# A change to a kernel

A Trainium2 kernel in raw Bass for eight cores. Each change is traced through the code before it is run; then its result is given, and at the end why.

## The inputs

From the reference program:

~~~python
kernel_name = 'mk_seq_postln_d1_jaxref_1024_76fb9e'
def setup_inputs(seed: int = 0):
    np.random.seed(seed)
    _w = jnp.asarray
    def _L0_attn_setup():
        import jax, jax.numpy as jnp
        import numpy as np
        N_HEADS = 16
        ROPE_BASE = 10000.0
        def _rope_tables(seq_len, d_head, dtype):
            inv_freq = 1.0 / ROPE_BASE ** (jnp.arange(0, d_head, 2, dtype=jnp.float32) / d_head)
            t = jnp.arange(seq_len, dtype=jnp.float32)
            freqs = t[:, None] * inv_freq[None, :]
            return (jnp.cos(freqs).astype(dtype), jnp.sin(freqs).astype(dtype))
        def _apply_rope(x, cos, sin):
            half = x.shape[-1] // 2
            x1, x2 = (x[..., :half], x[..., half:])
            return jnp.concatenate([x1 * cos - x2 * sin, x2 * cos + x1 * sin], axis=-1)
        key = jax.random.key(seed)
        k1, k2, k3 = jax.random.split(key, 3)
        d_model = 1024
        x = jax.random.normal(k1, (2, 2048, d_model), dtype=jnp.float32)
        w_qkv = jax.random.normal(k2, (d_model, 3 * d_model), dtype=jnp.float32) * d_model ** (-0.5)
        w_out = jax.random.normal(k3, (d_model, d_model), dtype=jnp.float32) * d_model ** (-0.5)
        return {'x': x, 'w_qkv': w_qkv, 'w_out': w_out}
    _L0_attn_in = _L0_attn_setup()
    def _L0_ffn_setup():
        import jax, jax.numpy as jnp
        import numpy as np
        HIDDEN = 1024
        INNER = 4096
        def _weight_quant(w):
            scale = 1.0 / jnp.clip(jnp.mean(jnp.abs(w)), 1e-05)
            wq = jnp.clip(jnp.round(w * scale), -1.0, 1.0) / scale
            return w + jax.lax.stop_gradient(wq - w)
        def _act_quant(x):
            scale = 127.0 / jnp.clip(jnp.max(jnp.abs(x), axis=-1, keepdims=True), 1e-05)
            xq = jnp.clip(jnp.round(x * scale), -128.0, 127.0) / scale
            return x + jax.lax.stop_gradient(xq - x)
        def _bitlinear(x, w):
            return jnp.einsum('bsi,oi->bso', _act_quant(x), _weight_quant(w))
        key = jax.random.key(seed)
        k0, k1, k2, k3 = jax.random.split(key, 4)
        x = jax.random.normal(k0, (4, 2048, HIDDEN), dtype=jnp.float32)
        w_gate = jax.random.normal(k1, (INNER, HIDDEN), dtype=jnp.float32) / np.sqrt(HIDDEN)
        w_up = jax.random.normal(k2, (INNER, HIDDEN), dtype=jnp.float32) / np.sqrt(HIDDEN)
        w_down = jax.random.normal(k3, (HIDDEN, INNER), dtype=jnp.float32) / np.sqrt(INNER)
        return {'x': x, 'w_gate': w_gate, 'w_up': w_up, 'w_down': w_down}
    _L0_ffn_in = _L0_ffn_setup()
    _d = {
        "L0_attn_x": _L0_attn_in["x"],
        "L0_attn_w_qkv": _L0_attn_in["w_qkv"],
        "L0_attn_w_out": _L0_attn_in["w_out"],
        "L0_ffn_w_gate": _L0_ffn_in["w_gate"],
        "L0_ffn_w_up": _L0_ffn_in["w_up"],
        "L0_ffn_w_down": _L0_ffn_in["w_down"],
    }
    _x0 = _d["L0_attn_x"]
    _d["L0_attn_x"] = jax.random.normal(jax.random.fold_in(jax.random.key(seed), 1), (8, 2048, 1024), dtype=_x0.dtype)
    del _x0
    return _d
~~~

## The kernel

This version passes the check below. Parts that the changes do not touch are left out, as marked.

~~~python
import contextlib
import numpy as np
import ml_dtypes
import concourse.bass as bass
import concourse.mybir as mybir
from concourse.bass_utils import run_bass_kernel_spmd
F32 = mybir.dt.float32
F16 = mybir.dt.float16
BF16 = mybir.dt.bfloat16
FP8 = mybir.dt.float8e4
AF = mybir.ActivationFunctionType
ALU = mybir.AluOpType
AXX = mybir.AxisListType.X
S = 2048
D = 1024
H = 16
DH = 64
NP = 8
INNER = 4096
NT = 16
NW = INNER * D
CSTAB = 25.0
UN = 2048
# ... lines 24 to 28 left out
RND16 = 1536.0
F8_STEP = 2.0 ** -9
# ... lines 31 to 34 left out
class Lane:
# ... lines 36 to 41 left out
    def need(self, after):
        want = []
        for tok in after:
            if tok is None:
                continue
            sem, val = tok
            if self.seen.get(sem.name, 0) >= val:
                continue
            self.seen[sem.name] = val
            want = [w for w in want if w[0].name != sem.name] + [tok]
        return want
    def do(self, fn, *after):
        self.n += 1
        self.q.append((fn, self.need(after), self.sem, 1))
        return (self.sem, self.n)
    def quiet(self, fn, *after):
        self.q.append((fn, self.need(after), None, 0))
    def dma(self, slot, out, in_, *after):
        slot.n += 16
        self.q.append((lambda e: e.dma_start(out=out, in_=in_),
                       self.need(after), slot.sem, 16))
        return (slot.sem, slot.n)
    def turn(self, slot, out, in_, *after):
        slot.n += 16
        self.q.append((lambda e: e.dma_start_transpose(out=out, in_=in_),
                       self.need(after), slot.sem, 16))
        return (slot.sem, slot.n)
    def emit(self, eng):
        for fn, want, sem, k in self.q:
            last = None
            if self.embed and want:
                last = want[-1]
                want = want[:-1]
            for s, v in want:
                eng.wait_ge(s, v)
            ins = fn(eng)
            if last is not None:
                ins.wait_op(last[0], last[1], "sem-ge")
            if sem is not None:
                ins.then_inc(sem, k)
class Slot:
# ... lines 83 to 85 left out
    def tok(self):
        return (self.sem, self.n)
def build_program():
    nc = bass.Bass("TRN2", target_bir_lowering=False)
    d_x = nc.dram_tensor("x", [S, D], F32, kind="ExternalInput").ap()
    d_xu = nc.dram_tensor("xu", [8, 128, UN], F32, kind="ExternalInput").ap()
    d_wqk = nc.dram_tensor("wqk", [8, 128, UN], F32, kind="ExternalInput").ap()
    d_wv = nc.dram_tensor("wv", [4, 128, UN], F32, kind="ExternalInput").ap()
    d_wo = nc.dram_tensor("wo", [4, 128, UN], F32, kind="ExternalInput").ap()
    d_wg = nc.dram_tensor("wg", [16, 128, UN], F32, kind="ExternalInput").ap()
    d_wu = nc.dram_tensor("wu", [16, 128, UN], F32, kind="ExternalInput").ap()
    d_wd = nc.dram_tensor("wd", [16, 128, UN], F32, kind="ExternalInput").ap()
    d_cst = nc.dram_tensor("cst", [128, NCST], F32, kind="ExternalInput").ap()
    d_pos = nc.dram_tensor("pos", [128, 512], F32, kind="ExternalInput").ap()
# ... lines 100 to 108 stand in the diff
        def sem(name):
            return es.enter_context(nc.semaphore(name))
        pe = Lane(sem("pe"), False)
        act = Lane(sem("act"), True)
        dve = Lane(sem("dve"), True)
        pool = Lane(sem("pool"), True)
        sp = Lane(sem("sp"), False)
        def slots(name, n):
            return [Slot(sem(f"{name}{i}")) for i in range(n)]
        place = {"n": 0}
        def at(name, off, shape, dt):
            place["n"] += 1
            size = int(np.prod(shape[1:])) * mybir.dt.size(dt)
            assert SB0 + off + size <= SBEND, (off, shape)
            t = nc.alloc_sbuf_tensor_at(f"{name}_{place['n']}", [shape[0], int(np.prod(shape[1:]))],
                                        dt, offset=SB0 + off)
            v = t[:]
            if len(shape) == 3:
                v = v.rearrange("p (a b) -> p a b", a=shape[1])
            if len(shape) == 4:
                v = v.rearrange("p (a b c) -> p a b c", a=shape[1], b=shape[2])
            return v
        K = 1024
        cst = at("cst", 0, [128, NCST], F32)
        ones = at("ones", 320, [128, 128], F32)
# ... lines 134 to 139 stand in the diff
        o_xT = O
        o_V = o_xT + 32 * K
        o_QK = o_V + 32 * K
        o_cs = o_QK + 24 * K
        o_E = o_cs + 8 * K
        o_LR = o_E + 10 * K
        o_ao = o_LR + 8 * K
        o_wqk = o_ao + 2 * K
        o_swp = o_wqk + 8 * K
        o_pb = o_swp + 8 * K
        o_ring = o_pb + 16 * K
        xT = at("xT", o_xT, [128, 8, S], BF16)
        V = at("V", o_V, [128, NT, H * DH], BF16)
        QK = [[at("QK", o_QK + (2 * b + w) * 4 * K, [128, S], BF16) for w in range(2)] for b in range(3)]
        cosT = at("cosT", o_cs, [128, S], BF16)
        sinT = at("sinT", o_cs + 4 * K, [128, S], BF16)
        E = [at("E", o_E + i * 2 * K, [128, 2, 512], BF16) for i in range(5)]
        Lb = [at("Lb", o_LR + i * 2 * K, [128, 512], F32) for i in range(2)]
        Rb = [at("Rb", o_LR + (2 + i) * 2 * K, [128, 512], F32) for i in range(2)]
        ao = [at("ao", o_ao + i * K, [128, 512], BF16) for i in range(2)]
        wqk = [at("wqk", o_wqk + i * 4 * K, [128, 8, 256], BF16) for i in range(2)]
        swp = [at("swp", o_swp + i * 4 * K, [128, S], BF16) for i in range(2)]
        wv = at("wv", o_pb, [128, 8, 1024], BF16)
        cmp_ = [at("cmp", o_pb + i * 4 * K, [128, UN], FP8) for i in range(2)]
        f8o = [at("f8o", o_pb + 8 * K + i * 2 * K, [128, UN], FP8) for i in range(4)]
        NR = 7
        ring = [at("ring", o_ring + i * 8 * K, [128, UN], F32) for i in range(NR)]
        tb = [at("tb", o_E + i * 2 * K, [128, 512], F32) for i in range(8)]
        tbb = [at("tbb", o_E + (16 + i) * K, [128, 512], BF16) for i in range(3)]
        TG = at("TG", o_xT, [128, 8, 4096], FP8)
        TD = at("TD", o_V, [128, 32, 1024], FP8)
        TU = at("TU", o_ring, [128, 8, 4096], FP8)
        wo = at("wo", o_wqk, [128, 8, 1024], BF16)
        h = at("h", o_QK, [128, 8, 512], F32)
        y2 = [at("y2", o_QK + 16 * K, [128, 1024], F32)]
        xqT = [at("xqT", o_cs + i * 2 * K, [128, 8, 128], BF16) for i in range(2)]
# ... lines 176 to 188 stand in the diff
        AV = [banks(f"av_{i}") for i in range(2)]
        SU = banks("su")
        PJ = banks("pj")
        G = [SC[0][:, i * 512:(i + 1) * 512] for i in range(2)]
        U = [SC[1][:, i * 512:(i + 1) * 512] for i in range(2)]
        DN = AV
        OP = PJ
        def c_(i):
            return cst[:, i:i + 1]
        for i, v in enumerate(CONST_VALS):
            nc.const_aps.register(F32, v, c_(3 + i))
        s_c = slots("sc", 4)
        t_cst = sp.dma(s_c[0], cst, d_cst)
        t_pos = sp.dma(s_c[1], tb[0], d_pos)
        t_one = sp.dma(s_c[3], ones, d_ones)
        s_ring = slots("rg", NR)
        free = [None] * NR
        pend = []
        def load(src, i):
            t = sp.dma(s_ring[i], ring[i], src, free[i])
            pend.append((i, t))
        def take():
            return pend.pop(0)
        src = [d_wqk[0], d_xu[0], d_xu[1]] + [d_wv[i] for i in range(4)]
        src += [d_xu[i] for i in range(2, 8)]
        kinds = ["qk", "x", "x"] + ["v"] * 4 + ["x"] * 6
        wsrc = [d_wg, d_wu, d_wd]
        NK = 4
        bg = []
        for m in range(3):
# ... lines 219 to 226 stand in the diff
        rest = bg[npre:]
        per = -(-len(rest) // 7)
        for c in range(7):
            if c + 2 < 8:
                k = next(k for k in range(len(rest)) if rest[k][0] != "B" or rest[k][2] < 16 - NK)
                seq += rest[:k] + [("qk", c + 2)]
                seq += rest[k:per]
# ... lines 234 to 249 stand in the diff
                load(allsrc[nload["n"]], i)
                nload["n"] += 1
        for i in range(NR):
            top_up(i)
        f_hi, f_lo = c_(0), c_(1)
        a1 = dve.do(lambda e: e.tensor_scalar(tb[1], tb[0], f_hi, 0.0, ALU.mult, ALU.add), t_cst, t_pos)
        a2 = dve.do(lambda e: e.scalar_tensor_tensor(tb[2], tb[0], f_lo, tb[1], ALU.mult, ALU.add), a1)
        a3 = dve.do(lambda e: e.tensor_scalar(tb[3], tb[2], INV2PI, RND32, ALU.mult, ALU.add), a2)
        a4 = dve.do(lambda e: e.tensor_scalar(tb[4], tb[3], -RND32, 0.0, ALU.add, ALU.add), a3)
        a5 = dve.do(lambda e: e.scalar_tensor_tensor(tb[5], tb[4], -TPI_HI, tb[2], ALU.mult, ALU.add), a4)
        a6 = dve.do(lambda e: e.scalar_tensor_tensor(tb[6], tb[4], -TPI_LO, tb[5], ALU.mult, ALU.add), a5)
        a7 = dve.do(lambda e: e.tensor_scalar(tb[7], tb[6], PI_CL, -PI_CL, ALU.min, ALU.max), a6)
        b1 = act.do(lambda e: e.activation(tbb[0], tb[7], AF.Sin), a7)
        b2 = act.do(lambda e: e.activation(tbb[1], tb[7], AF.Sin, scale=-1.0), a7)
        b3 = act.do(lambda e: e.activation(tb[1], tb[7], AF.Sin, scale=0.5), a7)
        a8 = dve.do(lambda e: e.tensor_tensor(tb[3], tb[1], tb[1], ALU.mult), b3)
        a9 = dve.do(lambda e: e.tensor_scalar(tbb[2], tb[3], -2.0, 1.0, ALU.mult, ALU.add), a8)
        s_t = slots("tb", 2)
        for k, tk in ((1, b2), (0, b1), (2, a9)):
            for q in range(4):
                pool.dma(s_t[0], d_tab[k][:, q * 512:(q + 1) * 512],
                         tbb[k][q * 32:(q + 1) * 32, :], tk)
        tt = s_t[0].tok()
        for b in range(4):
            pool.dma(s_t[1], cosT[b * 32:(b + 1) * 32, :], d_tab[2], tt)
            pool.dma(s_t[1], sinT[b * 32:(b + 1) * 32, :], d_tab[0 if b % 2 else 1], tt)
        t_tab = s_t[1].tok()
# ... lines 277 to 291 left out
        wqk_free = [None, None]
# ... lines 293 to 297 left out
        for kd in kinds:
            i, tk = take()
            if kd == "qk":
                t_wqk[0] = cast(wqk[0], i, tk)
            elif kd == "x":
                nb, hf = nx // 2, nx % 2
                nx += 1
                t_x[(nb, hf)] = cast(xT[:, hf * 4:hf * 4 + 4, nb * 512:(nb + 1) * 512], i, tk)
            else:
                n, hf = nv // 2, nv % 2
# ... lines 308 to 311 left out
        swp_free = [None] * 2
        qk_free = [None] * 3
        t_rope = {}
        fill = []
        def proj_group(c, w, nb, bk="pj"):
            B = PJ if bk == "pj" else SU
            out = []
            for kc in range(8):
                def one(kc=kc):
                    toks = []
                    if kc == 0:
                        while c not in t_wqk:
                            bg_item()
                        toks = [t_wqk[c], t_x[(nb, 0)], t_x[(nb, 1)], pj_free[bk]]
                    cuts = ((0, 128),) if c == 0 else ((0, 64), (64, 128))
                    for a, z in cuts:
                        fn = lambda e, a=a, z=z: e.matmul(
# ... lines 329 to 336 left out
                    dst = QK[c % 3][w][:, nb * 512:(nb + 1) * 512]
# ... lines 338 to 345 left out
        def rope(c, w, t2):
            X, W = QK[c % 3][w], swp[w]
# ... lines 348 to 361 left out
        def later(n, fn):
            todo.append((clock["n"] + n, fn))
# ... lines 364 to 380 left out
        def run_thr():
            while thr_due:
                m = thr_due.pop(0)
                if t_thr[m] is None:
                    thresholds(m)
        hold = {}
        t_wo = []
        t_thr = [None] * 3
        f8n = {"n": 0}
        s_f8 = slots("f8", 4)
        f8tok = [None] * 4
        cmp_free = [None, None]
        t_tern = [[], [], []]
        t_wvdone = {}
        def bg_item():
            u = seq.pop(0)
            i, tk = hold.pop((u[1], u[2])) if kept(u) else take()
            if u[0] == "qk":
                c = u[1]
                t_wqk[c] = dve.do(lambda e: e.tensor_copy(wqk[c % 2],
                                  ring[i].rearrange("p (a b) -> p a b", a=8)), tk, wqk_free[c % 2])
# ... lines 402 to 420 stand in the diff
                    later(2, lambda: top_up(i))
                if n == 15:
                    later(3, lambda: thr_due.append(m))
                return
            while t_thr[m] is None:
                if len(fill) % 8 == 0:
                    if m not in thr_due:
                        thr_due.append(m)
                    run_thr()
                else:
                    fill.pop(0)()
# ... lines 432 to 434 left out
            rs = wsc[:, m * 4:m * 4 + 1]
            t1 = dve.do(lambda e: e.tensor_scalar(cmp_[k], ring[i], rs, F8_STEP, ALU.mult, ALU.min, saturate=False),
                        tk, t_thr[m], cmp_free[k], t_wvdone["t"])
            t2 = dve.do(lambda e: e.tensor_scalar(f8o[k4], cmp_[k], -F8_STEP, 1.0 / F8_STEP,
                                                  ALU.max, ALU.mult, saturate=False),
                        t1, f8tok[k4])
            cmp_free[k] = t2
            free[i] = t2
            slot = s_f8[k4]
            f8tok[k4] = (slot.sem, slot.n + 16)
            t_tern[m].append(f8tok[k4])
            def store():
# ... lines 447 to 464 left out
        for nb in range(4):
# ... lines 466 to 469 left out
            for hf in range(2):
                for tq in range(4 * nb, 4 * nb + 4):
                    b = vn % 4
                    vn += 1
                    for kc in range(8):
                        fn = lambda e, kc=kc, b=b, tq=tq, hf=hf: e.matmul(
# ... lines 476 to 484 left out
                    dst = V[:, tq, hf * 512:(hf + 1) * 512]
                    sv = VB[b]
                    vb_free[b] = act.do(lambda e, dst=dst, sv=sv: e.activation(dst, sv, AF.Copy), t)
                    t_V[(tq, hf)] = vb_free[b]
# ... lines 489 to 495 left out
        SC = [t.rearrange("p (a b) -> p a b", a=2) for t in SC]
        LAG = 3
        NE = 5
        steps = [(c, j, kc) for c in range(NP) for j in range(4) for kc in range(4 * j + 4)]
        nstep = len(steps)
        t_exp = {}
        t_av = {}
        t_E = {}
        av_free = [None, None]
        su_free = pj_free["su"]
        r_free = [None, None]
        s_ao = slots("ao", 2)
        s_aop = slots("aop", 2)
        ao_last = [None, None]
        ao_tok = {}
        nfill = 0.0
# ... lines 512 to 518 stand in the diff
            c, j, kc = steps[s]
            r = kc - 4 * j
            lo = 128 * r if r > 0 else 0
            Q, Kt = QK[c % 3]
            out = SC[s % 2]
            toks = [t_rope[(c, 0)], t_rope[(c, 1)], t_exp.get(s - 2)]
            if s < 2:
                toks += [vb_free[2 * s], vb_free[2 * s + 1]]
            for hh in range(2):
                p0 = hh * 64
                fn = lambda e, p0=p0, hh=hh: e.matmul(
                    out[:, hh, lo:512], Kt[p0:p0 + 64, kc * 128:(kc + 1) * 128],
                    Q[p0:p0 + 64, j * 512 + lo:(j + 1) * 512], start=True, stop=True)
                if hh == 0:
                    pe.quiet(fn, *toks)
                else:
                    t = pe.do(fn)
            Et = E[s % NE]
            more = [t_av.get(s - NE)]
            if s < NE:
                more += [t_tabw]
            t2 = act.do(lambda e: e.activation(Et[:, :, lo:512], out[:, :, lo:512], AF.Exp,
                                               bias=c_(4), scale=0.125), t, *more)
            t_exp[s] = t2
# ... lines 543 to 548 left out
        def attend(s):
            c, j, kc = steps[s]
# ... lines 551 to 554 left out
            for what in range(2):
                for hh in range(2):
                    dst = (AV[n % 2], SU)[what][hh * 64:(hh + 1) * 64, lo:512]
                    w = (V[:, kc, (2 * c + hh) * 64:(2 * c + hh + 1) * 64], onesb)[what]
                    fn = lambda e, hh=hh, w=w, dst=dst: e.matmul(dst, w, E[s % NE][:, hh, lo:512],
                                                                 start=st_, stop=sp_)
                    toks = []
                    if what == 0 and hh == 0:
                        toks = [t_E[s], t_V[(kc, c // 4)], t_onb]
                        if kc == 0:
                            toks += [av_free[n % 2]]
                    if what == 1 and hh == 0 and kc == 0:
                        toks = [su_free]
                    if what == 1 and hh == 1:
                        t_av[s] = pe.do(fn)
                    else:
                        pe.quiet(fn, *toks)
            if sp_:
                finish_block(c, j, n, t_av[s])
        def finish_block(c, j, n, t):
# ... lines 575 to 577 left out
            e1 = act.do(lambda e: e.activation(Lb[p], SU, AF.Ln), t, *more)
            su_free = e1
            e2 = act.do(lambda e: e.activation(Rb[p], Lb[p], AF.Exp, scale=-1.0), e1, r_free[p])
            def norm():
                o = ao[p]
                n2 = dve.do(lambda e: e.tensor_tensor(o, AV[p], Rb[p], ALU.mult), e2, ao_last[p], *more)
                r_free[p] = n2
                av_free[p] = n2
# ... lines 586 to 600 stand in the diff
        aot_free = [None, None]
        xt_free = [None, None]
        t_in = {}
        def load_tile(t):
            p = t % 2
            q, sl = (sp, s_in) if t > 1 else (pool, s_inp)
            a = q.dma(sl[p], aot[p], d_aor.rearrange("c p s -> p c s")[:, :, t * 128:(t + 1) * 128],
                      aot_free[p], *[ao_tok[(c, t // 4)] for c in range(NP)])
            b = q.dma(sl[2 + p], xt[p], d_x[t * 128:(t + 1) * 128, :], xt_free[p])
            t_in[t] = (a, b)
        op_free = None
        s_xr = Slot(sem("xr"))
        s_hr = slots("hr", 4)
        xraw_free = [None]
        hraw_free = [None] * 4
        t_xraw = {}
        t_hraw = {}
        g_free = [None, None]
        u_free = [None, None]
        dn_free = [None, None]
        sg_free = [None, None]
        h_free = [None] * 8
# ... lines 623 to 629 stand in the diff
            return st[:, k:k + 1]
        def cols(t, i, n):
            k = (t % 5) * 36 + i
            return st[:, k:k + n]
        tk1 = {}
        t_y1 = {}
        t_xq = {}
        t_xqT = {}
# ... lines 638 to 651 stand in the diff
                    pe.quiet(fn, t_in[t][0], *t_wo, op_free)
                elif c < 7:
# ... lines 654 to 662 stand in the diff
                aot_free[p] = tm
                xt_free[p] = a
# ... lines 665 to 676 stand in the diff
            g = dve.do(lambda e: e.reciprocal(col(t, 18), col(t, 17)), f)
            dve.do(lambda e: e.tensor_tensor(col(t, 19), col(t, 17), gmean, ALU.mult))
# ... lines 679 to 684 stand in the diff
            xq_free = t_xraw[t] = sp.turn(s_xr, xraw, xq[0], t_xq[t], xraw_free[0])
        def xtrans(t):
            o = xqT[t % 2].rearrange("p a b -> p (a b)")
            t_xqT[t] = dve.do(lambda e: e.tensor_scalar(o, xraw.rearrange("p a b -> p (a b)"), -RND16, None, ALU.add),
                              t_xraw[t], xqT_free[t % 2])
            xraw_free[0] = t_xqT[t]
        def gateup(t, n):
            b = n % 2
            x_ = xqT[t % 2]
            for dst, W, wt in ((G[b], TG, t_w[0][n // 2]), (U[b], TU, t_w[1][n // 2])):
                fr = g_free[b] if dst is G[b] else u_free[b]
                for kc in range(8):
                    fn = lambda e, kc=kc, dst=dst, W=W: e.matmul(
# ... lines 698 to 704 stand in the diff
                        tm = pe.do(fn)
                if W is TG:
                    a = act.do(lambda e: e.activation(sg[b], G[b], AF.Silu, scale=col(t, 19)),
                               tm, t_hs[t], sg_free[b])
                    g_free[b] = a
                else:
                    if n == 7:
                        xqT_free[t % 2] = tm
                    c = dve.do(lambda e: e.tensor_tensor(h[:, n, :], U[b], sg[b], ALU.mult),
                               tm, a, h_free[n])
                    u_free[b] = c
                    sg_free[b] = c
                    t_h2[n] = dve.do(lambda e: e.tensor_reduce(col(t, 21 + n), h[:, n, :], AXX, ALU.max,
                                                               apply_absolute_value=True), c)
        def hquant(t):
            a = dve.do(lambda e: e.tensor_reduce(col(t, 29), cols(t, 21, 8), AXX, ALU.max), t_h2[7])
            b = dve.do(lambda e: e.tensor_scalar(col(t, 30), col(t, 29), col(t, 20), 1e-5,
                                                 ALU.mult, ALU.max), a, t_hs[t])
# ... lines 723 to 729 stand in the diff
                                                             bias=c_(6), scale=col(t, 32)),
# ... lines 731 to 799 stand in the diff
                c, j, kc = steps[s]
                if j == 0 and kc == 0:
                    while not all((c, w) in t_rope for w in range(2)):
                        if fill and len(fill) > 64 * (NP - 1 - c):
                            fill.pop(0)()
                        tick()
                    if c > 0:
# ... lines 807 to 809 left out
                while fill and nfill >= 1:
                    if s == skip:
                        break
                    nfill -= 1
                    fill.pop(0)()
                    if len(fill) % 8 == 0:
                        skip = s + 1
                        break
                if len(fill) % 8 == 0:
                    run_thr()
# ... lines 820 to 826 stand in the diff
                bgdone -= 1
# ... lines 828 to 860 stand in the diff
            sp.emit(e)
            for sl in s_out:
                if sl.n:
                    e.wait_ge(sl.sem, sl.n)
        @block.tensor
        def _(e):
# ... lines 867 to 877 left out
def _units(w, cols):
    kk, nn = w.shape
    per = UN // cols
    a = w.reshape(kk // 128 // per, per, 128, nn // cols, cols)
    a = a.transpose(3, 0, 2, 1, 4).reshape(-1, 128, UN)
    return np.ascontiguousarray(a)
def kernel(L0_attn_x, L0_attn_w_qkv, L0_attn_w_out, L0_ffn_w_gate, L0_ffn_w_up,
# ... lines 885 to 901 left out
    fr = np.tile(if64, 4)
# ... lines 903 to 921 left out
~~~

## The check

Each version is built for the chip and then run in the instruction-level simulator with its race detector on. The run must end, and the outputs must be finite and agree with the reference within bounds. A version can fail by a data race, a semaphore race, a deadlock, NaN or inf, wrong values, a read of memory that it has not written, or a refusal by the build. The simulator fills memory that was never written with NaN and refuses most reads of bytes that still belong to an earlier tile.

## Change 1, to the kernel above

~~~diff
--- before.py
+++ after.py
@@ -100,9 +100,10 @@
     d_ones = nc.dram_tensor("ones", [128, 128], F32, kind="ExternalInput").ap()
     d_out = nc.dram_tensor("out", [S, D], F32, kind="ExternalOutput").ap()
     d_tern = [nc.dram_tensor(f"tern{m}", [128, 16 * UN], FP8, kind="Internal").ap()
-              for m in range(3)]
+              for m in range(2)]
     d_aor = nc.dram_tensor("aor", [NP, 128, S], BF16, kind="Internal").ap()
-    d_rcp = nc.dram_tensor("rcp", [NP * 4, 1024], F32, kind="Internal").ap()
+    d_hq = nc.dram_tensor("hqs", [NT, 128, INNER], F16, kind="Internal").ap()
+    d_y1 = nc.dram_tensor("y1s", [NT, 128, D], F32, kind="Internal").ap()
     d_tab = nc.dram_tensor("tab", [3, 32, S], BF16, kind="Internal").ap()
     es = contextlib.ExitStack()
     with es:
@@ -134,6 +135,8 @@
         part = at("part", 832, [128, 3, 16], F32)
         wsc = at("wsc", 1024, [128, 16], F32)
         tiny = at("tiny", 1088, [128, 64], F32)
+        dsc = at("dsc", 64, [128, NT], F32)
+        st2 = at("st2", 128, [128, 40], F32)
         st = at("st", 1344, [128, 180], F32)
         onesb = at("onesb", 2080, [128, 64], BF16)
         O = 2208
@@ -176,13 +179,16 @@
         sg = [at("sg", o_cs + 4 * K + i * K, [128, 512], BF16) for i in range(2)]
         hq = at("hq", o_E, [128, 8, 512], F16)
         hqT = at("hqT", o_LR, [128, 32, 128], BF16)
-        y1 = [at("y1", o_pb + i * 4 * K, [128, 1024], F32) for i in range(4)]
+        y1 = [at("y1", o_pb + i * 4 * K, [128, 1024], F32) for i in range(2)]
+        yr = [at("yr", o_pb + (2 + i) * 4 * K, [128, 1024], F32) for i in range(2)]
         o_tail = o_ring + 32 * K
         xt = [at("xt", o_tail + i * 8 * K, [128, 1024], F32) for i in range(2)]
         aot = [at("aot", o_tail + 4 * K + i * 8 * K, [128, 8, 128], BF16) for i in range(2)]
         xq = [at("xq", o_tail + 6 * K, [128, 1024], F16)]
         xraw = at("xraw", o_tail + 14 * K, [128, 8, 128], F16)
         hraw = at("hraw", o_tail + 16 * K, [128, 32, 128], F16)
+        dstg = [at("dstg", o_tail + 16 * K, [128, UN], F32), at("dstg", o_LR, [128, UN], F32)]
+        dcmp = [at("dcmp", o_QK + 16 * K + i * 2 * K, [128, UN], FP8) for i in range(2)]
         def banks(name, n=1):
             return es.enter_context(nc.psum_tensor(name, [128, n * 512], F32))[:]
         SC = [banks(f"sc_{i}", 2) for i in range(2)]
@@ -219,8 +225,8 @@
             bg += [("A", m, i) for i in range(NK if m else 0, 16)]
             if m < 2:
                 bg += [("A", m + 1, i) for i in range(NK)]
-            bg += [("B", m, i) for i in range(16 - NK, 16)]
-            bg += [("B", m, i) for i in range(16 - NK)]
+                bg += [("B", m, i) for i in range(16 - NK, 16)]
+                bg += [("B", m, i) for i in range(16 - NK)]
         seq = [("qk", 1)]
         npre = 15
         seq += bg[:npre]
@@ -234,16 +240,14 @@
                 rest = rest[per:]
             else:
                 seq += rest
-        seq += [("wo", i) for i in range(4)]
         def kept(u):
             return u[0] == "B" and u[2] >= 16 - NK
         def src_of(u):
             if u[0] == "qk":
                 return d_wqk[u[1]]
-            if u[0] == "wo":
-                return d_wo[u[1]]
             return wsrc[u[1]][u[2]]
         allsrc = list(src) + [src_of(u) for u in seq if not kept(u)]
+        allsrc += [d_wo[i] for i in range(4)]
         nload = {"n": 0}
         def top_up(i):
             if nload["n"] < len(allsrc):
@@ -402,19 +406,12 @@
                 free[i] = t_wqk[c]
                 later(2, lambda: top_up(i))
                 return
-            if u[0] == "wo":
-                q = u[1]
-                t_wo.append(dve.do(lambda e: e.tensor_copy(wo[:, 2 * q:2 * q + 2, :],
-                                   ring[i].rearrange("p (a b) -> p a b", a=2)),
-                                   tk, *wqk_free, *swp_free))
-                free[i] = t_wo[-1]
-                return
             kind, m, n = u
             if kind == "A":
                 t = dve.do(lambda e: e.tensor_reduce(part[:, m, n:n + 1], ring[i], AXX, ALU.add,
                                                      apply_absolute_value=True), tk)
                 t_part[m] = t
-                if n >= 16 - NK:
+                if n >= 16 - NK and m < 2:
                     hold[(m, n)] = (i, t)
                 else:
                     free[i] = t
@@ -512,7 +509,7 @@
         for c in range(1, NP):
             fill += pair_proj(c)
         bgdone = 0.0
-        bgrate = (len(seq) - 4) / float(nstep - 41)
+        bgrate = len(seq) / float(nstep - 58)
         blk = {"n": 0}
         t_lastsc = None
         def scores(s):
@@ -586,15 +583,15 @@
                 def store():
                     q, sl = (sp, s_ao) if c < NP - 1 else (pool, s_aop)
                     ao_tok[(c, j)] = ao_last[p] = q.dma(sl[p], d_aor[c][:, j * 512:(j + 1) * 512], o, n2)
-                later(2 if c < NP - 1 else 4, store)
-            later(4, norm)
-        s_w = slots("w2", 12)
-        t_w = [[], [], []]
+                later(2, store)
+            later(4 if c < NP - 1 else 2, norm)
+        s_w = slots("w2", 8)
+        t_w = [[None] * 4, [None] * 4]
         def load_w(m, dst, cells, q, *after):
             n = cells // 4
-            t_w[m].append(sp.dma(s_w[4 * m + q], dst[:, n * q:n * (q + 1), :],
+            t_w[m][q] = sp.dma(s_w[4 * m + q], dst[:, n * q:n * (q + 1), :],
                                  d_tern[m][:, q * 8192:(q + 1) * 8192].rearrange(
-                                     "p (a b) -> p a b", a=n), *after, *t_tern[m]))
+                                     "p (a b) -> p a b", a=n), *after, *t_tern[m])
         s_in = slots("in", 4)
         s_inp = slots("inp", 4)
         s_out = slots("ot", 2)
@@ -623,7 +620,15 @@
         hq_free = [None] * 8
         xq_free = None
         xqT_free = [None, None]
-        y1_free = [[], [], [], []]
+        y1_free = [[], []]
+        yr_free = [None, None]
+        s_y1 = slots("y1", 2)
+        s_yr = slots("yr", 2)
+        s_hs = slots("hs", 4)
+        t_y1s = {}
+        t_yr = {}
+        t_hs_ = {}
+        LAGD = 4
         gmean, umean, dmean = wsc[:, 2:3], wsc[:, 6:7], wsc[:, 10:11]
         def col(t, i):
             k = (t % 5) * 36 + i
@@ -638,14 +643,18 @@
         t_hq = {}
         t_hqT = {}
         t_h2 = {}
+        bank_free = {}
+        def cols2(t, i, n):
+            k = (t % 2) * 20 + i
+            return st2[:, k:k + n]
         t_stat = {}
         t_dn = {}
         t_hs = {}
-        def outproj(t, hf):
+        def outproj(t, hf, cs=range(8)):
             nonlocal op_free
             p = t % 2
-            y = y1[t % 4]
-            for c in range(8):
+            y = y1[p]
+            for c in cs:
                 fn = lambda e, c=c: e.matmul(OP, aot[p][:, c, :], wo[:, c, hf * 512:(hf + 1) * 512],
                                              start=(c == 0), stop=(c == 7))
                 if c == 0:
@@ -654,9 +663,11 @@
                     pe.quiet(fn)
                 else:
                     tm = pe.do(fn)
+            if cs[-1] < 7:
+                return
             a = dve.do(lambda e: e.tensor_tensor(y[:, hf * 512:(hf + 1) * 512], OP,
                                                  xt[p][:, hf * 512:(hf + 1) * 512], ALU.add),
-                       tm, t_in[t][1], *y1_free[t % 4])
+                       tm, t_in[t][1], *y1_free[p])
             op_free = a
             b = dve.do(lambda e: e.bn_stats(cols(t, 6 * hf, 6), y[:, hf * 512:(hf + 1) * 512]), a)
             if hf == 1:
@@ -665,12 +676,16 @@
                 if t + 2 < NT:
                     load_tile(t + 2)
                 tk1[t] = dve.do(lambda e: e.bn_aggr(cols(t, 12, 2), cols(t, 0, 12)), b)
-        def norm1(t):
-            y = y1[t % 4]
-            a = act.do(lambda e: e.activation(col(t, 14), col(t, 13), AF.Sqrt, bias=c_(5)), tk1[t])
-            b = dve.do(lambda e: e.reciprocal(col(t, 15), col(t, 14)), a)
+        def norm1(t, early=False):
+            y = y1[t % 2]
+            if early:
+                a = act.do(lambda e: e.activation(col(t, 14), col(t, 13), AF.Ln, bias=c_(5)), tk1[t])
+                b = act.do(lambda e: e.activation(col(t, 15), col(t, 14), AF.Exp, scale=-0.5), a)
+            else:
+                a = act.do(lambda e: e.activation(col(t, 14), col(t, 13), AF.Sqrt, bias=c_(5)), tk1[t])
+                b = dve.do(lambda e: e.reciprocal(col(t, 15), col(t, 14)), a)
             c = dve.do(lambda e: e.tensor_scalar(y, y, col(t, 12), col(t, 15), ALU.subtract, ALU.mult), b)
-            t_y1[t] = c
+            t_y1s[t] = sp.dma(s_y1[t % 2], d_y1[t], y, c)
             d = dve.do(lambda e: e.tensor_reduce(col(t, 16), y, AXX, ALU.max, apply_absolute_value=True), c)
             f = dve.do(lambda e: e.tensor_scalar(col(t, 17), col(t, 16), 1e-5, 1.0 / 127.0,
                                                  ALU.max, ALU.mult), d)
@@ -679,6 +694,7 @@
             t_hs[t] = dve.do(lambda e: e.tensor_tensor(col(t, 20), col(t, 17), umean, ALU.mult))
             t_xq[t] = act.do(lambda e: e.activation(xq[0], y, AF.Identity, bias=c_(6), scale=col(t, 18)),
                              g, xq_free)
+            y1_free[t % 2] = [t_y1s[t], t_xq[t]]
             xturn(t)
         def xturn(t):
             nonlocal xq_free
@@ -698,7 +714,7 @@
                         dst, x_[:, kc, :], W[:, n, kc * 512:(kc + 1) * 512],
                         start=(kc == 0), stop=(kc == 7))
                     if kc == 0:
-                        pe.quiet(fn, t_xqT[t], wt, fr, *(end1 if t == 0 else ()))
+                        pe.quiet(fn, t_xqT[t], wt, fr)
                     elif kc < 7:
                         pe.quiet(fn)
                     else:
@@ -723,7 +739,7 @@
             c = dve.do(lambda e: e.reciprocal(col(t, 31), col(t, 30)), b)
             d = dve.do(lambda e: e.tensor_scalar(col(t, 32), col(t, 31), col(t, 20), 127.0,
                                                  ALU.mult, ALU.mult), c)
-            dve.do(lambda e: e.tensor_scalar(col(t, 33), col(t, 30), dmean, 1.0 / 127.0,
+            dve.do(lambda e: e.tensor_scalar(dsc[:, t:t + 1], col(t, 30), dmean, 1.0 / 127.0,
                                              ALU.mult, ALU.mult))
             for n in range(8):
                 t_hq[n] = act.do(lambda e, n=n: e.activation(hq[:, n, :], h[:, n, :], AF.Identity,
@@ -731,69 +747,138 @@
                                  d, hq_free[n])
                 h_free[n] = t_hq[n]
                 if n % 2 == 1:
-                    hturn(n // 2)
-        def hturn(g):
-            t_hraw[g] = sp.turn(s_hr[g], hraw[:, g * 8:(g + 1) * 8, :],
-                                hq[:, 2 * g:2 * g + 2, :].rearrange("p a b -> p (a b)"),
-                                t_hq[2 * g + 1], hraw_free[g])
-            hq_free[2 * g] = hq_free[2 * g + 1] = t_hraw[g]
-        def htrans(g):
+                    g = n // 2
+                    t_hs_[(t, g)] = sp.dma(s_hs[g], d_hq[t][:, g * 1024:(g + 1) * 1024],
+                                           hq[:, 2 * g:2 * g + 2, :].rearrange("p a b -> p (a b)"), t_hq[n])
+                    hq_free[n - 1] = hq_free[n] = t_hs_[(t, g)]
+        def hturn(t, g):
+            t_hraw[g] = sp.turn(s_hr[g], hraw[:, g * 8:(g + 1) * 8, :], d_hq[t][:, g * 1024:(g + 1) * 1024],
+                                t_hs_[(t, g)], hraw_free[g])
+        def yload(t):
+            t_yr[t] = sp.dma(s_yr[t % 2], yr[t % 2], d_y1[t], t_y1s[t], yr_free[t % 2])
+        def htrans(t, g):
             o = hqT[:, g * 8:(g + 1) * 8, :].rearrange("p a b -> p (a b)")
             r = hraw[:, g * 8:(g + 1) * 8, :].rearrange("p a b -> p (a b)")
-            t_hqT[g] = dve.do(lambda e: e.tensor_scalar(o, r, -RND16, None, ALU.add), t_hraw[g], t_dn.get("last"))
+            t_hqT[g] = dve.do(lambda e: e.tensor_scalar(o, r, -RND16, None, ALU.add), t_hraw[g], t_dn.get(g))
             hraw_free[g] = t_hqT[g]
-        def down(t):
-            for kc in range(32):
-                for hf in range(2):
-                    fn = lambda e, kc=kc, hf=hf: e.matmul(
-                        DN[hf], hqT[:, kc, :], TD[:, kc, hf * 512:(hf + 1) * 512],
-                        start=(kc == 0), stop=(kc == 31))
-                    if kc == 31 and hf == 1:
-                        tm = pe.do(fn)
-                    else:
-                        pe.quiet(fn, *([t_hqT[kc // 8], t_w[2][kc // 8], dn_free[hf]] if kc % 8 == 0 else ()))
-            t_dn["last"] = tm
-            y = y1[t % 4]
+            if t + 1 < NT:
+                hturn(t + 1, g)
+        def down(t, banks_, last=False):
+            order = [(kc, hf) for kc in range(32) for hf in range(2)]
+            if last:
+                order = [(kc, hf) for hf in range(2) for kc in range(32)]
+            tm = [None, None]
+            for kc, hf in order:
+                fn = lambda e, kc=kc, hf=hf: e.matmul(
+                    banks_[hf], hqT[:, kc, :], TD[:, kc, hf * 512:(hf + 1) * 512],
+                    start=(kc == 0), stop=(kc == 31))
+                toks = []
+                if kc % 8 == 0:
+                    toks = [t_hqT[kc // 8], bank_free.get(id(banks_[hf]))]
+                if kc % 2 == 0:
+                    toks.append(t_td[kc // 2])
+                if kc % 8 == 7 and (hf == 1 or kc == 31):
+                    want = pe.need(toks)
+                    assert not want
+                    t_ = pe.do(fn)
+                    if hf == 1:
+                        t_dn[kc // 8] = t_
+                    if kc == 31:
+                        tm[hf] = t_
+                else:
+                    pe.quiet(fn, *toks)
+            return tm
+        def evac(t, banks_, tm):
+            y = yr[t % 2]
             o = y2[0]
             for hf in range(2):
                 sl = slice(hf * 512, (hf + 1) * 512)
                 a = dve.do(lambda e, sl=sl, hf=hf: e.scalar_tensor_tensor(
-                    o[:, sl], DN[hf], col(t, 33), y[:, sl], ALU.mult, ALU.add),
-                    tm, t_y1[t], s_out[0].tok())
-                dn_free[hf] = a
-                b = dve.do(lambda e, sl=sl, hf=hf: e.bn_stats(cols(t, 6 * hf, 6), o[:, sl]), a)
-            y1_free[t % 4] = [a]
-            t_stat[t] = dve.do(lambda e: e.bn_aggr(cols(t, 12, 2), cols(t, 0, 12)), b)
+                    o[:, sl], banks_[hf], dsc[:, t:t + 1], y[:, sl], ALU.mult, ALU.add),
+                    tm[hf], t_yr[t], s_out[0].tok())
+                bank_free[id(banks_[hf])] = a
+                b = dve.do(lambda e, sl=sl, hf=hf: e.bn_stats(cols2(t, 6 * hf, 6), o[:, sl]), a)
+            yr_free[t % 2] = a
+            t_stat[t] = dve.do(lambda e: e.bn_aggr(cols2(t, 12, 2), cols2(t, 0, 12)), b)
         def norm2(t):
             o = y2[0]
-            a = act.do(lambda e: e.activation(col(t, 14), col(t, 13), AF.Sqrt, bias=c_(5)), t_stat[t])
-            b = dve.do(lambda e: e.reciprocal(col(t, 15), col(t, 14)), a)
-            c = dve.do(lambda e: e.tensor_scalar(o, o, col(t, 12), col(t, 15), ALU.subtract, ALU.mult), b)
-            sp.dma(s_out[0], d_out[t * 128:(t + 1) * 128, :], o, c)
-        stage = {"n": 0}
+            a = act.do(lambda e: e.activation(cols2(t, 14, 1), cols2(t, 13, 1), AF.Sqrt, bias=c_(5)), t_stat[t])
+            b = dve.do(lambda e: e.reciprocal(cols2(t, 15, 1), cols2(t, 14, 1)), a)
+            for hf in range(2):
+                sl = slice(hf * 512, (hf + 1) * 512)
+                c = dve.do(lambda e, sl=sl: e.tensor_scalar(o[:, sl], o[:, sl], cols2(t, 12, 1), cols2(t, 15, 1),
+                                                            ALU.subtract, ALU.mult), b)
+                sp.dma(s_out[0], d_out[t * 128:(t + 1) * 128, sl], o[:, sl], c)
+        s_ds = slots("ds", 2)
+        t_ds = {}
+        ds_free = [None, None]
+        dcmp_free = [None, None]
+        t_td = {}
+        t_op = {}
+        def dload(i):
+            t_ds[i] = sp.dma(s_ds[i % 2], dstg[i % 2], d_wd[i], ds_free[i % 2])
+        def dunit(i, step):
+            k = i % 2
+            if step == 0:
+                rs = wsc[:, 8:9]
+                t_op[i] = dve.do(lambda e: e.tensor_scalar(dcmp[k], dstg[k], rs, F8_STEP, ALU.mult, ALU.min,
+                                                           saturate=False), t_ds[i], t_thr[2], dcmp_free[k])
+                ds_free[k] = t_op[i]
+                if i + 2 < 16:
+                    dload(i + 2)
+            else:
+                o = TD[:, 2 * i:2 * i + 2, :].rearrange("p a b -> p (a b)")
+                t_td[i] = dcmp_free[k] = dve.do(lambda e: e.tensor_scalar(o, dcmp[k], -F8_STEP, 1.0 / F8_STEP,
+                                                                          ALU.max, ALU.mult, saturate=False),
+                                                t_op[i], end1[0])
+        stage = {"tg": 0, "tu": 0, "wo": 0, "in": 0}
+        wo_in = []
+        def tu(q):
+            load_w(1, TU, 8, q, free[q])
+        def put_wo(q):
+            i, tk = wo_in[q]
+            t_wo.append(dve.do(lambda e: e.tensor_copy(wo[:, 2 * q:2 * q + 2, :],
+                                                       ring[i].rearrange("p (a b) -> p a b", a=2)),
+                               tk, *wqk_free, *swp_free))
+            free[i] = t_wo[-1]
+            if i < 4:
+                tu(i)
         def last_pair(s):
             nonlocal op_free, xq_free
-            if stage["n"] == 0 and not fill:
-                stage["n"] = 1
+            if not stage["tg"] and not fill:
+                stage["tg"] = 1
                 for q in range(4):
-                    later(1 + 6 * q, lambda q=q: load_w(0, TG, 8, q, wqk_free[(NP - 1) % 2]))
-            if stage["n"] == 1 and not seq:
-                stage["n"] = 2
+                    later(1 + 4 * q, lambda q=q: load_w(0, TG, 8, q, wqk_free[(NP - 1) % 2]))
+            if not stage["tu"] and not seq and t_thr[2] is not None:
+                stage["tu"] = 1
+                wo_in.extend(take() for q in range(4))
+                held = [i for i, tk in wo_in]
+                for n, q in enumerate(q for q in range(4) if q not in held):
+                    later(2 + 3 * n, lambda q=q: tu(q))
+            if stage["tu"] and not stage["wo"] and all((NP - 1, w) in t_rope for w in range(2)):
+                stage["wo"] = 1
                 for q in range(4):
-                    load_w(1, TU, 8, q, *free[0:4])
+                    later(1 + q, lambda q=q: put_wo(q))
+            if stage["wo"] and not stage["in"] and len(t_wo) == 4 and (NP - 1, 0) in ao_tok:
+                stage["in"] = 1
                 xt_free[:] = [free[4], free[5]]
                 aot_free[:] = [free[4], free[5]]
                 xq_free = free[4]
                 xraw_free[0] = free[5]
-                hraw_free[:] = [free[6]] * 4
-                y1_free[:] = [[cmp_free[0]], [cmp_free[1]], [f8tok[0], f8tok[1]], [f8tok[2], f8tok[3]]]
+                ds_free[0] = free[6]
+                y1_free[:] = [[cmp_free[0]], [cmp_free[1]]]
+                yr_free[:] = [None, None]
                 op_free = pj_free["pj"]
-            if stage["n"] == 2 and (NP - 1, 0) in ao_tok:
-                stage["n"] = 3
                 load_tile(0)
                 load_tile(1)
-                for i in range(4):
-                    later(9 + 2 * i, lambda i=i: outproj(i // 2, i % 2))
+                n = 8
+                for t in range(2):
+                    for hf in range(2):
+                        for a in range(2):
+                            later(n, lambda t=t, hf=hf, a=a: outproj(t, hf, range(4 * a, 4 * a + 4)))
+                            n += 1
+                    later(n, lambda t=t: norm1(t, True))
+                later(n + 8, lambda: xtrans(0))
         skip = -1
         for s in range(nstep + LAG):
             if s < nstep:
@@ -820,7 +905,7 @@
             if s >= LAG:
                 attend(s - LAG)
             tick()
-            if s < nstep and c >= NP - 2:
+            if c >= NP - 2:
                 last_pair(s)
             bgdone += bgrate
             while seq and bgdone >= 1:
@@ -828,33 +913,60 @@
                 bg_item()
         end1 = [(pe.sem, pe.n), (act.sem, act.n)]
         flush()
-        dn_free[:] = av_free
-        norm1(0)
-        xtrans(0)
-        norm1(1)
-        for q in range(4):
-            load_w(2, TD, 32, q, *end1)
-        for t in range(NT + 1):
-            if t + 2 < NT:
-                outproj(t + 2, 0)
-            for n in range(8):
-                if t < NT:
+        assert 0 in t_xqT and 1 in t_xq
+        ds_free[1] = r_free[1]
+        g_free[:] = [t_exp[nstep - 2]] * 2
+        u_free[:] = [t_exp[nstep - 1]] * 2
+        bank_free[id(DN[0])], bank_free[id(DN[1])] = av_free
+        dload(0)
+        dload(1)
+        for t in range(NT + LAGD):
+            td = t - LAGD
+            if t < NT:
+                if t + 2 < NT:
+                    outproj(t + 2, 0)
+                if t == LAGD - 1:
+                    pass
+                if td >= 0:
+                    yload(td)
+                for n in range(8):
                     gateup(t, n)
-                if n == 1 and t + 2 < NT:
-                    outproj(t + 2, 1)
-                if t >= 1 and n % 2 == 0:
-                    htrans(n // 2)
-                if n == 3 and t >= 2:
-                    norm2(t - 2)
-                if n == 7 and t + 1 < NT:
-                    xtrans(t + 1)
-                if n == 7 and t + 2 < NT:
-                    norm1(t + 2)
-            if t < NT:
+                    if t < LAGD:
+                        dunit(4 * t + n // 2, n % 2)
+                    if n == 1 and t + 2 < NT:
+                        outproj(t + 2, 1)
+                    if td >= 0 and n % 2 == 0:
+                        htrans(td, n // 2)
+                    if n == 3 and td >= 1:
+                        norm2(td - 1)
+                    if n == 7 and t + 1 < NT:
+                        xtrans(t + 1)
+                    if n == 7 and t + 2 < NT:
+                        norm1(t + 2)
+                if t == LAGD - 1:
+                    for g in range(4):
+                        hraw_free[g] = t_op[14]
+                        hturn(0, g)
                 hquant(t)
-            if t >= 1:
-                down(t - 1)
-        norm2(NT - 1)
+                if td >= 0:
+                    tm = down(td, DN)
+                    if t + 1 < NT:
+                        evac(td, DN, tm)
+                    else:
+                        held = (td, DN, tm)
+            else:
+                B = DN if (t - NT) % 2 else G
+                if t == NT:
+                    bank_free[id(G[0])], bank_free[id(G[1])] = g_free
+                yload(td)
+                for g in range(4):
+                    htrans(td, g)
+                tm = down(td, B, td == NT - 1)
+                evac(*held)
+                norm2(held[0])
+                held = (td, B, tm)
+        evac(*held)
+        norm2(held[0])
         block = es.enter_context(nc.Block())
         @block.sync
         def _(e):
~~~

### Trace

1. Hunks in order.
 - `d_tern` drops to two tensors, `d_rcp` goes, and `d_hq` and `d_y1` arrive, one slab per tile.
 - `dsc` sits at bytes 64..128 and `st2` at 128..288.
 - `y1` becomes two buffers and `yr` takes the other two. `dstg[0]` overlays `hraw` (ring 6), `dstg[1]` overlays `o_LR`, and `dcmp` overlays `y2`.
 - `bg` loses the B units of m=2. `wo` leaves `seq` and its loads go at the end of `allsrc`.
 - A units of m=2 are no longer held, and `bgrate` changes.
 - The `norm` and `store` delays change. `t_w` is indexed by quarter, with eight semaphores.
 - `outproj` can be issued in halves over `c`. `norm1` gets an `early` form and stores y1 to DRAM.
 - `gateup` loses its `end1` wait. hq goes through DRAM, and `down`, `evac` and `norm2` are rewritten with lag 4.
 - `dunit` ternarises w_down on the spot. `last_pair` is restaged, and tiles 0 and 1 are normalised inside the attention loop.

2. Small tables. `ones` starts at 320 and `st2` ends at 128+160=288, so those two do not meet. `cst` starts at 0 with NCST columns. NCST is left out, so whether it stays within 16 columns is not decided here.

3. Does the background queue still drain? m=0 gives 16+4+16=36 units, m=1 gives 12+4+16=32, m=2 gives 12: 80 in all. Less 15 leaves 65, so `per` is 10. Six slices of ten leave five for the `else`. `next(...)` always finds a unit, since at least 15 remain each time. With 7 `qk` units `seq` holds 87 when it is built, and `bgrate` divides what is left of it by 320-58, so it empties near step 262. The four wo loads are the last in `allsrc` and enter the ring as A units of m=2 free their slots. `wo_in.extend(take() ...)` waits for `t_thr[2] is not None`, after `later(3, ...)`, by which time those loads are pending.

4. TU over ring slots 0..3. Quarter q is 2*4096 fp8 bytes, 8 KiB, exactly slot q. A slot without wo is loaded after its last `free[q]`. A slot with wo is loaded from `put_wo` after `free[i] = t_wo[-1]`. `t_w[m][q]` is therefore filled for all q before `gateup`.

5. Is `yr_free[:] = [None, None]` safe, when `yr` lies on `f8o`? The stores of `f8o` are the tokens in `t_tern[1]`, and `load_w` on the same SP queue waits `*t_tern[m]`. By `yload(0)` at t=4 SP has seen them all. That closes it.

6. `dstg`. `dload(0)` waits `ds_free[0] = free[6]`, ring 6's last reader. `dload(1)` waits `r_free[1]`, which after `flush()` should be the last block's DVE norm (the lines that set p are left out). `hraw_free[g] = t_op[14]` covers `dstg[0]`, because unit 14 is its last user. `hqT` replaces `dstg[1]` on DVE after unit 15, whose second op waited `t_op[15]`. `dcmp` precedes `y2`, since `evac(0)` waits matmuls that waited `t_td[15]`.

7. The hq round trip. The ACT write waits `hq_free[n]`, the store waits `t_hq[n]`, and `hturn` waits `t_hs_[(t, g)]`. Each tile has its own DRAM slab. All transposes are issued from SP, so there is one transposing stream, as the Trainium skill's DMA page on crossbar transposes asks.

8. Now the early tiles in `last_pair`. Start with n=8.
 - For t=0 four outproj halves go at 8..11, n becomes 12, and `later(12, norm1(0, True))` follows.
 - For t=1 the halves go at 12..15, n becomes 16, and `later(16, norm1(1, True))` follows.
 - After the loop comes `later(n + 8, lambda: xtrans(0))`, that is 24.

 The removed code had the order `norm1(0)`, `xtrans(0)`, `norm1(1)`. The new order is `norm1(0)`, `norm1(1)`, `xtrans(0)`. Does a buffer with one copy lie between them?

9. `norm1` ends with `xturn(t)`: `xq_free = t_xraw[t] = sp.turn(s_xr, xraw, xq[0], t_xq[t], xraw_free[0])`. `xraw` is one buffer `[128, 8, 128]`, not indexed by t. Its guard `xraw_free[0]` is set to `free[5]` in the "in" stage, and then only in `xtrans`, by `xraw_free[0] = t_xqT[t]`. Tracing:
 - `norm1(0)`: turn 0 waits `t_xq[0]` and `free[5]`, and brings `s_xr` to 16.
 - `norm1(1)`: ACT rewrites `xq[0]` after `xq_free`, which is turn 0. Turn 1 waits `t_xq[1]` and `xraw_free[0]`, still `free[5]`. It writes `xraw` and brings `s_xr` to 32.
 - `xtrans(0)`: DVE waits `t_xraw[0]` (16) and `xqT_free[0]`, None, then reads all of `xraw`.

10. Can anything else put turn 1 after the read by `xtrans(0)`? Turn 1 depends on ACT's `t_xq[1]`, which depends on the DVE reciprocal `g` inside `norm1(1)`. That op stands before `xtrans(0)` in the DVE queue. Nothing that turn 1 waits on follows the read. In the other direction `xtrans(0)` waits only for 16, which turn 0 gives, so the read does not wait for turn 1 to land either. The write and the read are unordered. If turn 1 lands first, `xqT[0]` holds tile 1's activations and token rows 0..127 are wrong.

11. Could the omitted `tick`, lines 364 to 380, reverse the two? `later` stores `clock["n"] + n`, so the due counts are 16 and 24. The tick body is unseen, but due counts make `norm1(1)` first. The `assert 0 in t_xqT and 1 in t_xq` checks that both exist, not their order.

12. The rest of the loop: `xtrans(1)` at t=0, n=7 comes before `norm1(2)`, so turn 2 waits `t_xqT[1]`. From there the guard is in step, and the fault is confined to tiles 0 and 1.

13. Remaining places. In `down`, `assert not want` is reached only with kc%8==7, which is odd, so `toks` is empty. `G` as the drain target has `bank_free` from `g_free`. `g_free` starts at `t_exp[318]`, an even step, hence SC[0]. `s_xr` reaches 32 only after turn 0 has finished, through the `xq` wait, so its count is not ambiguous.

14. Weighing. The transposing DMA of tile 1 into `xraw` and the DVE read of `xraw` for tile 0 have no semaphore path between them on any schedule. A race detector would meet that before any output is compared, and wrong values are the same fault seen later. No deadlock was found on the way there. The forecast is a data race on `xraw`.

Verdict before the run: it fails with a data race (chance of passing: 5 in 100).

### Result

The version failed with a data race.

~~~text
RaceCondition: Single-core race (core 0)
READ(xraw_81_123) without proper synchronization with prior op WRITE(xraw_81_123) that updates xr to 32, but this READ only waited on xr >= 16. The prior op is SDMA packets on HWDGE queue of SP (qSPDynamicHW) engines 0,1,2,3,4,5,6,7,8,9,10,11,12,13,14,15 (#174 on engine 0).
Prior Instruction I-445 :  SP DmaTransposeAnt out=[dt.float16@xraw_81_123_set:[[1024, 128], [128, 8], [1, 128]]] in=[dt.float16@xq_80_122_set:[[1024, 128], [1, 1024]]] tile_src_rows=16 tile_src_cols=128  update:S[xr]+=16
Current Instruction I-9618 : DVE TensorScalarPtr wait:S[xr]>=16 out=[dt.bfloat16@xqT_66_108_set:[[1024, 128], [1, 1024]]] in=[dt.float16@xraw_81_123_set:[[1024, 128], [1, 1024]], -1536] op0=AluOpType.add reverse0=False op1=AluOpType.bypass reverse1=False apply_transpose=False is_tensor_scalar_addr=False is_scalar_tensor_tensor=False is_tensor_tensor_scan=False negate_second_output=False  update:S[dve]++1
~~~

## Trying a fix

Steps 8 to 11 found this fault. The prior write, I-445 on SP, is turn 1 of step 9, taking `xr` to 32; the current read, I-9618 on DVE, is `xtrans(0)`, waiting for 16. A repair has to put `xtrans(0)` ahead of `norm1(1, True)`, so that turn 1 takes `t_xqT[0]`.

~~~diff
--- before.py
+++ after.py
@@ -878,6 +878,7 @@
                             later(n, lambda t=t, hf=hf, a=a: outproj(t, hf, range(4 * a, 4 * a + 4)))
                             n += 1
-                    later(n, lambda t=t: norm1(t, True))
-                later(n + 8, lambda: xtrans(0))
+                    if t == 1:
+                        later(n + 8, lambda: xtrans(0))
+                    later(n + 9 * t, lambda t=t: norm1(t, True))
         skip = -1
         for s in range(nstep + LAG):
~~~

`norm1(0)` stays at 12, `xtrans(0)` at 24, and `norm1(1)` moves to 25; both the due counts and the order of the `later` calls agree. Turn 1 then waits for `t_xqT[0]` through `xraw_free[0]`. The new risk is small: tile 1's norm may be left to `flush()`, ahead of the assert. A second fault hidden in the rest of this large change, or in the column count `NCST`, weighs more. Chance of passing: 77 in 100.

The patched version passed the check.

The run confirms that `xtrans(0)` issued before `norm1(1, True)` removes the reported race; the patched version was not run on a chip. It cures the fault: turn 1 takes `t_xqT[0]` as its guard. The sentence that a repair has to move `norm1(1, True)` was too strict: by the wait lists only turn 1 must follow the read, so holding back `xturn(1)` alone would order the two as well (not tried). It gives up nine counts of head start for tile 1's norm, due at 25 instead of 16. The main loop needs no mending, since `xtrans(t + 1)` there already precedes `norm1(t + 2)`.

## Why change 1 failed

A guard token is read when the call is traced, so, unless another wait orders the two, the consumer of a single buffer has to be traced before the next producer takes the guard. The rule comes from the code's wait lists and the message. The order `norm1(0)`, `xtrans(0)`, `norm1(1)` protected the earlier passing kernel.

On hardware the race could give wrong values (not run there). The Trainium skill's overview adds that engines run in parallel and synchronise only through semaphores, so `xqT[0]` could hold quantised activations of tile 1.

The trace in hindsight. The forecast was right, by the real cause. Steps 8 to 10 decided it and hold. Step 11 rested on the left-out `tick`, and the result settles that doubt for the failing version: turn 1 was issued without a wait for the read. Step 2 (NCST) and the part of step 6 on `r_free[1]` also rested on left-out lines. The patched version keeps those lines and passed, so the check found no fault there. The trace named no second fault, and the passing run showed none.

To carry over. When a change reorders calls that produce into and consume from a single-copy buffer, check that the guard token the next producer takes has already been renewed by the previous consumer at the moment the producer's call is traced, or that another wait orders the two.
